# A change to a kernel

A Trainium2 kernel in raw Bass. Each change is traced through the code before it is run; then its result is given, and at the end why.

## The inputs

From the reference program:

~~~python
kernel_name = 'mk_perceiver_d1_seqx_r8_2c7224'
~~~

The reference program's inputs, by name, type and shape:

~~~text
x: float32 [64, 64, 128]
ctx_1024: float32 [64, 128, 128]
mask_Bx1x1xS2_ik0: int32 [64, 1, 1, 128]
L0_xattn_Wq: float32 [128, 128]
L0_xattn_bq: float32 [128]
L0_xattn_Wk: float32 [128, 128]
L0_xattn_bk: float32 [128]
L0_xattn_Wv: float32 [128, 128]
L0_xattn_bv: float32 [128]
L0_xattn_Wo: float32 [128, 128]
L0_xattn_bo: float32 [128]
L0_attn_Wq: float32 [128, 512]
L0_attn_Wk: float32 [128, 512]
L0_attn_Wv: float32 [128, 128]
L0_attn_Wg: float32 [128, 128]
L0_attn_Wgk1: float32 [128, 16]
L0_attn_Wgk2: float32 [16, 512]
L0_attn_bgk2: float32 [512]
L0_attn_Wo: float32 [128, 128]
L0_attn_gnw: float32 [32]
L0_ffn_router_w: float32 [128, 8]
L0_ffn_router_b: float32 [8]
L0_ffn_w1: float32 [8, 128, 1024]
L0_ffn_w2: float32 [8, 512, 128]
~~~

## The kernel

This version passes the check below. Parts that the changes do not touch are left out, as marked.

~~~python
from contextlib import ExitStack
import concourse.bass as bass
from concourse import mybir
F32 = mybir.dt.float32
BF16 = mybir.dt.bfloat16
I32 = mybir.dt.int32
ALU = mybir.AluOpType
ACT = mybir.ActivationFunctionType
AX = mybir.AxisListType
P = 128
B, SQ, D = 64, 64, 128
SK = 128
H, DH = 16, 8
EPS = 1e-5
SCALE = DH ** -0.5
MASKED = -1000000000.0
NT = B * SQ // P
NU = 4
ROW = 2 * D + 2
VW = 32
def cross_attention(nc, rows, xres, ident, wts, slots, x, ctx_in, mask, Wq, bq, Wk, bk, Wv, bv, Wo, bo, ident_in, heads_in):
# ... lines 22 to 24 left out
    with ExitStack() as ctx:
        def sb(name, shape, dt=F32):
            return ctx.enter_context(nc.sbuf_tensor(name, shape, dt))
# ... lines 28 to 38 left out
        halfs = sb("halfs", [P, 1])
# ... lines 40 to 42 left out
        stats, aggr, veps, rstd = sb("stats", [P, 2, 6]), sb("aggr", [P, 2, 2]), sb("veps", [P, 2]), sb("rstd", [P, 2])
        xn = sb("xn", [P, 2, D])
        xt = sb("xt", [P, 2, 384])
# ... lines 46 to 54 left out
        S = [psum("S0"), psum("S1")]
# ... lines 56 to 70 left out
        def run(eng, step, tail):
            for i in range(3):
                step(i, i % 2)
            with eng.Fori(3, NT - 3, 2) as i:
                step(i, 1)
                step(i + 1, 0)
            for i in range(NT - 3, NT):
                step(i, i % 2)
            tail(NT)
        def from_(i, k):
            return not isinstance(i, int) or i >= k
        def has(i, k):
            return not isinstance(i, int) or i + k < NT
# ... lines 84 to 86 left out
        def _(sp):
            def load(i, p):
                sp.dma_start(xres[:, bass.ds(i, 1), :], x_t[bass.ds(i, 1)].rearrange("n p d -> p n d")).then_inc(tile_in[p], 16)
                sp.dma_start(cin[:, p], ctx_t[bass.ds(i, 1)].rearrange("n k b d -> k (n b) d")).then_inc(tile_in[p], 16)
                sp.dma_start(mki[0:1, p, :], mask_t[bass.ds(i, 1)].rearrange("n a c -> (n a) c")).then_inc(tile_in[p], 16)
# ... lines 92 to 96 left out
            with sp.Fori(2, NT - 1, 2) as i:
                for p in range(2):
                    sp.wait_ge(s["turned"], i + p - 1)
# ... lines 100 to 109 left out
        def _(pool):
            nc.gpsimd.memset(mki[:, :, :], 0).then_inc(ones_set, 1)
            nc.gpsimd.memset(halfs[:, :], -0.5).then_inc(ones_set, 1)
# ... lines 113 to 115 left out
            def power(i, p):
                pool.wait_ge(s["veps_ready"], i + 1)
                nc.gpsimd.tensor_tensor(rstd[:, p:p + 1], veps[:, p:p + 1], halfs[:, :], ALU.pow).then_inc(s["rstd_ready"], 1)
            def prepare(i, p):
                pool.wait_ge(tile_in[p], 48 * (half(i, p) + 1))
                if from_(i, 2):
                    pool.wait_ge(s["logits_ready"], NU * (i - 1))
                pool.wait_ge(s["stats_ready"], i + 1)
                pool.wait_ge(s["xn_ready"], i + 1)
                nc.gpsimd.tensor_tensor(xres[:, bass.ds(i, 1), :], xres[:, bass.ds(i, 1), :],
                                        bor[:, :].rearrange("p (n d) -> p n d", n=1), ALU.add).then_inc(s["residual_ready"], 1)
                nc.gpsimd.tensor_scalar(mkb[:, p, :], mki[:, p, :], MASKED, None, ALU.mult).then_inc(s["mask_ready"], 1)
            def spread(i, p):
                pool.wait_ge(s["q_out"], i + 1)
                if from_(i, 2):
                    pool.wait_ge(s["logits_ready"], NU * (i - 1))
                for b in range(2):
                    if b and from_(i, 1) and has(i, 1):
                        power(i + 1, 1 - p)
                    nc.gpsimd.tensor_tensor(
# ... lines 136 to 138 left out
                        ALU.mult).then_inc(s["q_spread"], 1)
# ... lines 140 to 147 left out
            nc.gpsimd.memset(wts["pad"][:, 2 * D:2 * D + 1].bitcast(I32), 1 << 20).then_inc(ones_set, 1)
# ... lines 149 to 157 left out
        def _(act):
# ... lines 159 to 172 left out
            def evacuate(i, u):
# ... lines 174 to 177 left out
                nc.scalar.activation(pts[:, u, :], PT[u % 2][:, :], ACT.Copy).then_inc(s["pt_out"], 1)
            def turned_out(i, p):
                act.wait_ge(s["turned"], i + 1)
                if from_(i, 2):
                    act.wait_ge(s["q_ready"], i - 1)
                nc.scalar.activation(xt[:, p, :], TB[:, 0:384], ACT.Copy).then_inc(s["turned_out"], 1)
            def k_out(i, p):
                act.wait_ge(s["kv_ready"], i + 1)
                if from_(i, 2):
                    act.wait_ge(s["logits_ready"], NU * (i - 1))
# ... lines 188 to 193 left out
            def ot_out(i):
                act.wait_ge(s["ot_ready"], i + 1)
                if from_(i, 1):
                    act.wait_ge(s["y_ready"], i)
                nc.scalar.activation(ot[:, :, :, :], KO[0:64, 256:512].rearrange("p (b t q) -> p t b q", b=2, t=2),
                                     ACT.Copy).then_inc(s["ot_out"], 1)
            def o_out(i):
# ... lines 201 to 203 left out
                nc.scalar.activation(osum[:, :], OB[:, :], ACT.Copy).then_inc(s["osum_ready"], 1)
            def step(i, p):
# ... lines 206 to 225 left out
            def tail(i):
                exp(i - 1, 3)
                evacuate(i - 1, 2)
                ot_out(i - 2)
                evacuate(i - 1, 3)
                o_out(i - 1)
                ot_out(i - 1)
# ... lines 233 to 237 left out
        def _(dve):
            def unit(i, u):
                n = NU * i + u
                lg = S[u % 2][:, :].rearrange("p (c k) -> p c k", k=SK)
                dve.wait_ge(s["logits_ready"], n + 1)
# ... lines 243 to 246 left out
                nc.vector.tensor_tensor(dif[:, u, :].rearrange("p (c k) -> p c k", k=SK), lg,
                                        mx[:, u % 2, :].rearrange("p (c a) -> p c a", a=1).broadcast_to([P, 4, SK]),
                                        ALU.subtract).then_inc(s["dif_ready"], 1)
            def norm(i, p):
                dve.wait_ge(tile_in[p], 48 * (half(i, p) + 1))
                xin = xres[:, bass.ds(i, 1), :]
                nc.vector.bn_stats(stats[:, p, :], xin.rearrange("p n d -> p (n d)")).then_inc(s["stats_ready"], 1)
                dve.wait_ge(s["stats_ready"], i + 1)
            def aggregate(i, p):
                nc.vector.bn_aggr(aggr[:, p, :], stats[:, p, :]).then_inc(s["aggr_ready"], 1)
                dve.wait_ge(s["aggr_ready"], i + 1)
                nc.vector.tensor_scalar(veps[:, p:p + 1], aggr[:, p, 1:2], EPS, None, ALU.add).then_inc(s["veps_ready"], 1)
            def scale(i, p):
                dve.wait_ge(s["rstd_ready"], i + 1)
                if from_(i, 2):
                    dve.wait_ge(s["turned"], i - 1)
                nc.vector.tensor_scalar(xn[:, p, :].rearrange("p (n d) -> p n d", n=1), xres[:, bass.ds(i, 1), :],
                                        aggr[:, p, 0:1], rstd[:, p:p + 1], ALU.subtract, ALU.mult).then_inc(s["xn_ready"], 1)
            def kv_out(i, p):
# ... lines 266 to 268 left out
                for b in range(2):
                    nc.vector.tensor_tensor(vx[:, p, b, :, 0:16],
                                            VY[:, P * b:P * b + P].rearrange("p (j w) -> p j w", j=8),
                                            bvr[:, :].rearrange("p (j w) -> p j w", j=8), ALU.add).then_inc(s["kv_out"], 1)
            def divide(i):
                dve.wait_ge(s["o_turned"], i + 1)
                if from_(i, 1):
                    dve.wait_ge(s["ot_ready"], i)
                nc.vector.reciprocal(rc[:, :].rearrange("p (b u j) -> p b u j", b=2, j=2), o_ps[:, :, :, :, 16]).then_inc(s["rc_ready"], 1)
                dve.wait_ge(s["rc_ready"], i + 1)
                for t in range(2):
                    r = slice(64 * t, 64 * t + 64)
                    for b in range(2):
                        nc.vector.tensor_tensor(on[r, b, :].rearrange("p (u j d) -> p u j d", u=NU, j=2), o_ps[r, b, :, :, 8 * t:8 * t + 8],
                                                rc[r, 8 * b:8 * b + 8].rearrange("p (u j a) -> p u j a", j=2, a=1).broadcast_to([64, NU, 2, 8]),
                                                ALU.mult).then_inc(s["on_ready"], 1)
            def add(i):
                dve.wait_ge(s["y_ready"], i + 1)
                dve.wait_ge(s["residual_ready"], i + 1)
                nc.vector.tensor_tensor(xres[:, bass.ds(i, 1), :], VY[:, 256:384].rearrange("p (n d) -> p n d", n=1),
                                        xres[:, bass.ds(i, 1), :], ALU.add).then_inc(s["x1_ready"], 1)
            def step(i, p):
# ... lines 291 to 306 left out
            def tail(i):
                add(i - 2)
                divide(i - 1)
                add(i - 1)
# ... lines 311 to 319 left out
        def _(pe):
            def logits(i, u, p):
# ... lines 322 to 337 left out
                last.then_inc(s["logits_ready"], 1)
# ... lines 339 to 346 left out
            def values(i, u, p):
# ... lines 348 to 351 left out
                if u == 0 and from_(i, 1):
                    pe.wait_ge(s["on_ready"], 4 * i)
# ... lines 354 to 364 left out
            def turn(i, p):
                pe.wait_ge(s["xn_ready"], i + 1)
# ... lines 367 to 371 left out
                nc.tensor.transpose(TB[:, 256:384], xn[:, p, :], ident[:, :]).then_inc(s["turned"], 1)
            def keys_values(i, p):
                pe.wait_ge(s["turned_out"], i + 1)
# ... lines 375 to 386 left out
            def queries(i, p):
                pe.wait_ge(s["turned_out"], i + 1)
                nc.tensor.matmul(TB[:, 384:512], wq[:, :], xt[:, p, 256:384], start=True, stop=True).then_inc(s["q_ready"], 1)
            def output_divided(i):
                pe.wait_ge(s["on_ready"], 4 * (i + 1))
                pe.wait_ge(s["k_out"], (i + 3) if has(i, 2) else NT)
            def turn_output(i):
                for b in range(2):
                    last = nc.tensor.transpose(KO[0:64, 256 + b * P:384 + b * P], on[:, b, :], ident[:, :])
                last.then_inc(s["ot_ready"], 1)
            def project(i):
                pe.wait_ge(s["ot_out"], i + 1)
                pe.wait_ge(s["kv_out"], 2 * (i + 4) if has(i, 3) else 2 * NT)
# ... lines 400 to 404 left out
                last.then_inc(s["y_ready"], 1)
            def step(i, p):
# ... lines 407 to 434 left out
            def tail(i):
                output_divided(i - 2)
                turn_prob(i - 1, 2)
                turn_output(i - 2)
                values(i - 1, 0, 1)
                values(i - 1, 1, 1)
                turn_prob(i - 1, 3)
                values(i - 1, 2, 1)
                project(i - 2)
                values(i - 1, 3, 1)
                turn_sums(i - 1)
                output_divided(i - 1)
                turn_output(i - 1)
                project(i - 1)
            pe.wait_ge(const_in, 16 * NCONST)
            pe.wait_ge(ones_set, 4)
            turn(0, 0)
# ... lines 452 to 458 stand in the diff
    with ExitStack() as ctx:
        def sb(name, shape, dt=F32):
            return ctx.enter_context(nc.sbuf_tensor(name, shape, dt))
        def psum(name):
# ... lines 463 to 465 left out
        xt = sb("g_xt", [D, NB, 512])
        xs = sb("g_xs", [D, 512])
        low = sb("g_low", [LR + 1, NB, 512])
        val = sb("g_val", [P, NB, T4, P])
        silu = sb("g_silu", [P, NB, 512])
# ... lines 471 to 476 stand in the diff
        qg, ki, am = (sb("g_" + n, [P, 2, 512]) for n in ("qg", "ki", "am"))
        gneg, gmag = sb("g_gneg", [P, 512]), sb("g_gmag", [P, 512])
        sq, on, og = sb("g_sq", [P, 512]), sb("g_on", [P, 512]), sb("g_og", [P, 512])
        ms, meps, rms = sb("g_ms", [P, 16]), sb("g_meps", [P, 16]), sb("g_rms", [P, 16])
        halfs = sb("g_halfs", [P, 16])
        Z, Q, K, A, O, T, U, V = (psum("g" + n) for n in "ZQKAOTUV")
        s = {n: sem("g_" + n) for n in (
            "set_up", "x_kept", "stats_ready", "aggr_ready", "veps_ready", "rstd_ready", "xn_ready", "turned", "turned_out", "low_ready",
# ... lines 485 to 491 stand in the diff
            for c in range(3):
                step(c)
            with eng.Fori(3, NB - 2, 1) as c:
                step(c)
            step(NB - 2)
            step(NB - 1)
            tail(NB)
        def from_(c, k):
            return c >= k if isinstance(c, int) else k <= 3
        def has(c, k):
            return c + k < NB if isinstance(c, int) else k <= 2
        def cols(t, c):
            return t[:, bass.ds(c, 1), :].rearrange("p a n -> p (a n)")
        @block.gpsimd
        def _(pool):
            nc.gpsimd.memset(halfs[:, :], -0.5).then_inc(s["set_up"], 1)
            nc.gpsimd.memset(low[:, :, :], 1.0).then_inc(s["set_up"], 1)
            nc.gpsimd.memset(am[:, :, :], 0.0).then_inc(s["set_up"], 1)
            nc.gpsimd.memset(reset[:, :], 1.0).then_inc(s["set_up"], 1)
            pool.wait_ge(s["set_up"], 4)
            nc.gpsimd.memset(reset[:, 0:512:SQ], 0.0).then_inc(s["set_up"], 3)
            def keep(c):
                pool.wait_ge(s["turned_out"], c + 1)
                nc.gpsimd.tensor_copy(cols(xt, c), xs[:, :]).then_inc(s["x_kept"], 1)
            def power(c):
                pool.wait_ge(s["veps_ready"], c + 1)
                nc.gpsimd.tensor_tensor(rstd[:, :], veps[:, :], halfs[:, 0:T4], ALU.pow).then_inc(s["rstd_ready"], 1)
            def total(n, par):
                pool.wait_ge(s["log_ready"], n + 1)
                nc.gpsimd.tensor_tensor(neg[:, par, :], neg[:, par, :], mag[:, par, :], ALU.add).then_inc(s["tot_ready"], 1)
            def gate_total(c):
                pool.wait_ge(s["glog_ready"], c + 1)
                nc.gpsimd.tensor_tensor(gneg[:, :], gneg[:, :], gmag[:, :], ALU.add).then_inc(s["gsum_ready"], 1)
# ... lines 525 to 549 stand in the diff
                act.wait_ge(s["turned"], c + 1)
                if from_(c, 1):
                    act.wait_ge(s["v_ready"], c)
                    act.wait_ge(s["x_kept"], c)
                nc.scalar.activation(xs[:, :], T[:, :], ACT.Copy).then_inc(s["turned_out"], 1)
            def low_out(c):
                act.wait_ge(s["low_ready"], c + 1)
                nc.scalar.activation(low[0:LR, bass.ds(c, 1), :].rearrange("p a n -> p (a n)"), T[0:LR, :], ACT.Copy).then_inc(s["low_out"], 1)
            def v_out(c):
                act.wait_ge(s["v_ready"], c + 1)
                nc.scalar.activation(val[:, bass.ds(c, 1), :, :].rearrange("p a t n -> p (a t n)"), V[:, :], ACT.Copy).then_inc(s["v_out"], 1)
            def front(n, par):
                act.wait_ge(s["z_ready"], n + 1)
                if not isinstance(n, int) or n >= 2:
                    act.wait_ge(s["cum_ready"], n - 1)
                nc.scalar.activation(neg[:, par, :], Z[:, :], ACT.Relu, scale=-1.0)
                nc.scalar.activation(mag[:, par, :], Z[:, :], ACT.Abs).then_inc(s["mag_ready"], 1)
                act.wait_ge(s["mag_ready"], n + 1)
                nc.scalar.activation(mag[:, par, :], mag[:, par, :], ACT.Exp, scale=-1.0).then_inc(s["exp_ready"], 1)
                act.wait_ge(s["exp_ready"], n + 1)
                nc.scalar.activation(mag[:, par, :], mag[:, par, :], ACT.Ln, bias=1.0).then_inc(s["log_ready"], 1)
# ... lines 571 to 589 left out
            def o_out(c):
                act.wait_ge(s["o_ready"], HG * (c + 1))
                if from_(c, 1):
                    act.wait_ge(s["ot_ready"], c)
                    act.wait_ge(s["ms_ready"], c)
                nc.scalar.activation(on[:, :], O[:, :], ACT.Copy).then_inc(s["o_out"], 1)
                act.wait_ge(s["o_out"], c + 1)
                nc.scalar.activation(sq[:, :], on[:, :], ACT.Square).then_inc(s["sq_ready"], 1)
            def step(c):
                for h in range(HG):
                    n = HG * c + h
                    if h == 1 and has(c, 1):
                        low_out(c + 1)
                    if h == 3 and has(c, 1):
                        v_out(c + 1)
                    if h < 3 or has(c, 1):
                        back(n + 1, (h + 1) % 2)
                    if h == 0 and has(c, 1):
# ... lines 608 to 619 stand in the diff
            gate_front(0)
            v_out(0)
            gate_sigmoid(0)
            front(1, 1)
            back(0, 0)
            front(2, 0)
            run(act, step, lambda c: o_out(c - 1))
        @block.vector
        def _(dve):
            def norm(c):
                for t in range(T4):
                    last = nc.vector.bn_stats(stats[:, t, :], xres[:, bass.ds(c * T4 + t, 1), :].rearrange("p n d -> p (n d)"))
                last.then_inc(s["stats_ready"], 1)
                dve.wait_ge(s["stats_ready"], c + 1)
            def aggregate(c):
                for t in range(T4):
                    last = nc.vector.bn_aggr(aggr[:, t, :], stats[:, t, :])
                last.then_inc(s["aggr_ready"], 1)
                dve.wait_ge(s["aggr_ready"], c + 1)
                nc.vector.tensor_scalar(veps[:, :], aggr[:, :, 1], EPS, None, ALU.add).then_inc(s["veps_ready"], 1)
            def unit(n, par, c):
# ... lines 641 to 644 left out
                nc.vector.scalar_tensor_tensor(out=qg[:, par, :], in0=Q[:, :], scalar=DK ** -0.5, in1=decay[:, par, :],
                                               op0=ALU.mult, op1=ALU.mult).then_inc(s["qg_ready"], 1)
# ... lines 647 to 652 left out
                nc.vector.tensor_tensor(ki[:, par, :], K[:, :], grow[:, par, :], ALU.mult).then_inc(s["ki_ready"], 1)
            def scan(n, par):
# ... lines 655 to 657 left out
                nc.vector.tensor_tensor_scan(cum[:, par, :], reset[:, :], neg[:, par, :], 0.0, ALU.mult, ALU.add).then_inc(s["cum_ready"], 1)
            def mask(n, par):
                for b in range(2):
                    r = slice(b * SQ, b * SQ + SQ)
                    nc.vector.copy_predicated(am[r, par, :].rearrange("p (t i) -> p t i", t=T4)[:, :, r],
                                              wts["causal"][r, :].rearrange("p (a i) -> p a i", a=1).broadcast_to([SQ, T4, SQ]),
                                              A[r, 0:T4 * SQ].rearrange("p (t i) -> p t i", t=T4)).then_inc(s["am_ready"], 1)
            def make_silu(c):
                dve.wait_ge(s["gsig_ready"], c + 1)
                nc.vector.tensor_tensor(cols(silu, c), T[:, :], gneg[:, :], ALU.mult).then_inc(s["silu_ready"], 1)
            def mean_square(c):
                dve.wait_ge(s["sq_ready"], c + 1)
                nc.vector.tensor_reduce(ms[:, :], sq[:, :].rearrange("p (a v) -> p a v", v=DV), AX.X, ALU.add).then_inc(s["ms_ready"], 1)
                dve.wait_ge(s["ms_ready"], c + 1)
                nc.vector.tensor_scalar(meps[:, :], ms[:, :], 1.0 / DV, EPS, ALU.mult, ALU.add).then_inc(s["meps_ready"], 1)
            def over_rms(c):
                dve.wait_ge(s["rms_ready"], c + 1)
                nc.vector.tensor_tensor(on[:, :].rearrange("p (a v) -> p a v", v=DV), on[:, :].rearrange("p (a v) -> p a v", v=DV),
                                        rms[:, :].rearrange("p (a b) -> p a b", b=1).broadcast_to([P, 16, DV]),
                                        ALU.mult).then_inc(s["on_ready"], 1)
            def gate(c):
                dve.wait_ge(s["ot_ready"], c + 1)
                dve.wait_ge(s["silu_ready"], c + 1)
                if from_(c, 1):
                    dve.wait_ge(s["y_ready"], c)
                nc.vector.scalar_tensor_tensor(out=og[:, :], in0=U[:, :], scalar=wts["gnw"][:, :], in1=cols(silu, c),
                                               op0=ALU.mult, op1=ALU.mult).then_inc(s["og_ready"], 1)
            def add(c):
# ... lines 686 to 691 stand in the diff
                    dve.wait_ge(s["turned"], c)
                for t in range(T4):
                    last = nc.vector.tensor_scalar(xn[:, t:t + 1, :], xres[:, bass.ds(c * T4 + t, 1), :],
                                                   aggr[:, t, 0:1], rstd[:, t:t + 1], ALU.subtract, ALU.mult)
                last.then_inc(s["xn_ready"], 1)
# ... lines 697 to 702 stand in the diff
                    if h > 0 or from_(c, 1):
                        mask(n - 1, (h + 1) % 2)
                    if h == 0 and from_(c, 2):
# ... lines 706 to 711 stand in the diff
                        aggregate(c + 2)
                    if h == 2:
                        if has(c, 2):
                            scale(c + 2)
# ... lines 716 to 721 stand in the diff
                            add(c - 2)
            def tail(c):
                dve.wait_ge(s["a_ready"], HG * c)
# ... lines 725 to 736 stand in the diff
                norm(c)
                aggregate(c)
                scale(c)
            make_silu(0)
            scan(0, 0)
            run(dve, step, tail)
        @block.tensor
        def _(pe):
            def turn(c):
                pe.wait_ge(s["xn_ready"], c + 1)
                if from_(c, 1):
                    pe.wait_ge(s["silu_ready"], c)
                for t in range(T4):
                    last = nc.tensor.transpose(T[:, t * P:t * P + P], xn[:, t, :], ident[:, :])
                last.then_inc(s["turned"], 1)
            def gate_low_rank(c):
                pe.wait_ge(s["turned_out"], c + 1)
                nc.tensor.matmul(T[0:LR, :], wts["wgk1"][:, :], xs[:, :], start=True, stop=True).then_inc(s["low_ready"], 1)
            def gate_values(c):
                pe.wait_ge(s["low_out"], c + 1)
                nc.tensor.matmul(T[:, :], wts["wg"][:, :], xs[:, :], start=True, stop=True).then_inc(s["gate_ready"], 1)
                if from_(c, 4) or not isinstance(c, int):
                    pe.wait_ge(s["x2_ready"], c - 3)
# ... lines 760 to 766 left out
            def queries(n, c, h):
# ... lines 768 to 771 left out
                nc.tensor.matmul(Q[:, :], wts["wq"][:, h * P:h * P + P], cols(xt, c), start=True, stop=True).then_inc(s["q_ready"], 1)
            def keys(n, c, h):
# ... lines 774 to 779 left out
                nc.tensor.matmul(K[:, :], wts["wk"][:, h * P:h * P + P], cols(xt, c), start=True, stop=True).then_inc(s["k_ready"], 1)
# ... lines 781 to 799 left out
            def turn_output(c):
                pe.wait_ge(s["on_ready"], c + 1)
                if from_(c, 1):
                    pe.wait_ge(s["og_ready"], c)
                for t in range(T4):
                    last = nc.tensor.transpose(U[:, t * P:t * P + P], on[:, t * P:t * P + P], ident[:, :])
                last.then_inc(s["ot_ready"], 1)
            def project(c):
                pe.wait_ge(s["og_ready"], c + 1)
                pe.wait_ge(s["v_out"], c + 4 if not isinstance(c, int) or c + 4 < NB else NB)
                if isinstance(c, int) and c >= NB - 2:
                    pe.wait_ge(s["x2_ready"], c)
                for t in range(T4):
                    last = nc.tensor.matmul(V[:, t * P:t * P + P], og[:, t * P:t * P + P], wts["wo"][:, :], start=True, stop=True)
                last.then_inc(s["y_ready"], 1)
            def step(c):
# ... lines 816 to 839 left out
            def tail(c):
                products(HG * c - 1, 1)
                outputs(HG * c - 2, 0, c - 1, 2)
                outputs(HG * c - 1, 1, c - 1, 3)
                turn_output(c - 2)
                project(c - 2)
                turn_output(c - 1)
                project(c - 1)
            pe.wait_ge(s["set_up"], NSET)
# ... lines 849 to 858 left out
            run(pe, step, tail)
def experts(nc, rows, xres, ident, wts, slots, out):
    NE, F = 8, 512
    NS = (B * SQ + NE * (P - 1)) // P
    FC = F // P
    DEEP = 6
    NB, T4 = NT // 4, 4
    out_rows = out.rearrange("b s d -> (b s) d")
    slot_rows = slots.rearrange("(n p) w -> n p w", p=P)
    with ExitStack() as ctx:
        def sb(name, shape, dt=F32):
            return ctx.enter_context(nc.sbuf_tensor(name, shape, dt))
        def psum(name):
# ... lines 872 to 880 stand in the diff
        cnt, inc = sb("e_cnt", [P, NE, NT]), sb("e_inc", [P, NE, NT])
        num, base = sb("e_num", [P, NE]), sb("e_base", [P, NE])
        numi = sb("e_numi", [P, NE], I32)
        ends, ones = sb("e_ends", [P, NE]), sb("e_ones", [P, NE])
        start = sb("e_start", [P, NT, NE])
        below = sb("e_below", [P, NS, NE])
        who, whoi = sb("e_who", [P, NS]), sb("e_whoi", [P, NS], I32)
        sx = sb("e_sx", [P, DEEP, ROW])
        sxt = sb("e_sxt", [D, 2, P])
        act_a, act_h, act_t = sb("e_a", [P, 2, F]), sb("e_h", [P, 2, F]), sb("e_t", [P, 2, FC, P])
        fin = sb("e_fin", [P, DEEP, D])
# ... lines 892 to 898 stand in the diff
        sx_in, stored = ([sem(f"e_{n}{b}") for b in range(DEEP)] for n in ("sx_in", "stored"))
        block = ctx.enter_context(nc.Block())
        def run(eng, step, tail):
            for j in range(DEEP):
                step(j, j, 0)
            with eng.Fori(1, (NS - 1) // DEEP, 1) as r:
                for b in range(DEEP):
                    step(r * DEEP + b, b, r)
            for j in range(NS - (NS - 1) % DEEP - 1, NS):
                step(j, j % DEEP, j // DEEP)
            tail(NS)
        def from_(j, k):
            return j >= k if isinstance(j, int) else True
        def has(j, k):
            return j + k < NS if isinstance(j, int) else True
        @block.sync
        def _(sp):
            def load(j, b, r):
                if from_(j, DEEP):
                    sp.wait_ge(stored[b], 16 * r)
                sp.dma_start(sx[:, b, :], slot_rows[bass.ds(j, 1)].rearrange("n p w -> (n p) w")).then_inc(sx_in[b], 16)
            sp.wait_ge(s["scattered"], 16 * NT)
# ... lines 921 to 935 stand in the diff
                nc.gpsimd.indirect_dma_start(out=slots, out_offset=bass.IndirectOffsetOnAxis(ap=posi[:, t:t + 1], axis=0),
                                             in_=rows[:, t, :], in_offset=None).then_inc(s["scattered"], 16)
            held = pool.alloc_register("last_token")
            pool.reg_mov(held, B * SQ - 1)
            last_token = pool.snap(held, min_val=0, max_val=B * SQ - 1)
            def store(j, b, r):
                pool.wait_ge(s["fin_ready"], j + 1)
                pool.sem_inc(s["passed"], 1)
                nc.gpsimd.indirect_dma_start(
                    out=out_rows, out_offset=bass.IndirectOffsetOnAxis(ap=sx[:, b, 2 * D:2 * D + 1].bitcast(I32), axis=0),
                    in_=fin[:, b, :], in_offset=None, bounds_check=last_token, oob_is_err=False).then_inc(stored[b], 16)
            def all_stored(j):
                for b in range(DEEP):
                    pool.wait_ge(stored[b], 16 * ((NS - b + DEEP - 1) // DEEP))
            run(pool, store, all_stored)
        @block.scalar
# ... lines 952 to 960 stand in the diff
            def turned_out(j, p):
                act.wait_ge(s["sx_turned"], j + 1)
                if from_(j, 2):
                    act.wait_ge(s["h_ready"], j - 1)
                nc.scalar.activation(sxt[:, p, :], XT[:, 0:P], ACT.Copy).then_inc(s["sx_out"], 1)
# ... lines 966 to 970 left out
            def at_out(j, p):
                act.wait_ge(s["at_ready"], j + 1)
                if from_(j, 2):
                    act.wait_ge(s["y_ready"], j - 1)
                nc.scalar.activation(act_t[:, p, :, :], AT[:, :].rearrange("p (c k) -> p c k", c=FC), ACT.Copy).then_inc(s["at_out"], 1)
            def step(j, b, r):
                p = b % 2
                if has(j, 1):
                    turned_out(j + 1, 1 - p)
                if from_(j, 1):
                    at_out(j - 1, 1 - p)
                silu(j, p)
            turned_out(0, 0)
# ... lines 984 to 1004 stand in the diff
                ins.then_inc(s["chain"], 1)
                dve.wait_ge(s["chain"], done[0])
            def over(ap, shape):
                return ap.broadcast_to(shape)
            dve.wait_ge(wts["ffn_loaded"], 16 * len(wts["ffn_weights"]))
            dve.wait_ge(s["logits_ready"], NB)
            then(nc.vector.tensor_tensor(lg[:, :, :], LG[:, 0:NT * NE].rearrange("p (t e) -> p t e", e=NE),
                                         over(wts["rb"][:, :].rearrange("p (a e) -> p a e", a=1), [P, NT, NE]), ALU.add))
            then(nc.vector.tensor_reduce(mx[:, :], lg[:, :, :], AX.X, ALU.max))
            nc.vector.tensor_tensor(dif[:, :, :], lg[:, :, :], over(mx[:, :].rearrange("p (t a) -> p t a", a=1), [P, NT, NE]),
                                    ALU.subtract).then_inc(s["route"], 3)
            dve.wait_ge(s["route"], 3)
            then(nc.vector.scalar_tensor_tensor(out=eq[:, :, :], in0=dif[:, :, :], scalar=0.0,
                                                in1=over(wts["order"][:, :].rearrange("p (a e) -> p a e", a=1), [P, NT, NE]),
                                                op0=ALU.is_equal, op1=ALU.mult))
            then(nc.vector.tensor_reduce(first[:, :], eq[:, :, :], AX.X, ALU.min))
            nc.vector.tensor_tensor(hot[:, :, :], over(first[:, :].rearrange("p (t a) -> p t a", a=1), [P, NT, NE]),
                                    over(wts["order"][:, :].rearrange("p (a e) -> p a e", a=1), [P, NT, NE]),
                                    ALU.is_equal).then_inc(s["route"], 1)
            dve.wait_ge(s["exp_ready"], 1)
            then(nc.vector.tensor_reduce(ssum[:, :], ex[:, :, :], AX.X, ALU.add))
            then(nc.vector.reciprocal(rows[:, :, 2 * D + 1], ssum[:, :]))
            dve.wait_ge(s["ranks_ready"], 1)
            then(nc.vector.tensor_copy(cnt[:, :, :], LG[:, 256:512].rearrange("p (t e) -> p e t", e=NE)))
            then(nc.vector.tensor_tensor_scan(inc[:, :, :].rearrange("p e t -> p (e t)"), wts["again"][:, :],
                                              cnt[:, :, :].rearrange("p e t -> p (e t)"), 0.0, ALU.mult, ALU.add))
            then(nc.vector.tensor_scalar(numi[:, :], inc[:, :, NT - 1], float(P - 1), None, ALU.add))
            then(nc.vector.tensor_scalar(numi[:, :], numi[:, :], 7, None, ALU.arith_shift_right))
            then(nc.vector.tensor_copy(num[:, :], numi[:, :]))
            then(nc.vector.tensor_tensor_scan(ends[:, :], ones[:, :], num[:, :], 0.0, ALU.mult, ALU.add))
            then(nc.vector.tensor_tensor(base[:, :], ends[:, :], num[:, :], ALU.subtract))
# ... lines 1036 to 1045 left out
            nc.vector.tensor_scalar(whoi[:, :], who[:, :], float(NE - 1), None, ALU.min).then_inc(s["who_ready"], 1)
            def gate(j, p):
# ... lines 1048 to 1050 left out
                nc.vector.tensor_tensor(act_h[:, p, :], HG[p][:, :], act_a[:, p, :], ALU.mult).then_inc(s["act_ready"], 1)
            def finish(j, b, r):
                dve.wait_ge(s["y_ready"], j + 1)
# ... lines 1054 to 1056 left out
                nc.vector.scalar_tensor_tensor(out=fin[:, b, :], in0=Y[:, 0:D], scalar=sx[:, b, 2 * D + 1:2 * D + 2],
                                               in1=sx[:, b, D:2 * D], op0=ALU.mult, op1=ALU.add).then_inc(s["fin_ready"], 1)
            def step(j, b, r):
# ... lines 1060 to 1062 left out
            def tail(j):
                finish(j - 2, (NS - 2) % DEEP, (NS - 2) // DEEP)
                finish(j - 1, (NS - 1) % DEEP, (NS - 1) // DEEP)
            run(dve, step, tail)
        @block.tensor
        def _(pe):
# ... lines 1069 to 1084 stand in the diff
            nc.tensor.matmul(LG[:, 0:256], wts["before"][:, :], hot[:, :, :].rearrange("p t e -> p (t e)"), start=True, stop=True)
            nc.tensor.matmul(LG[:, 256:512], wts["all"][:, :], hot[:, :, :].rearrange("p t e -> p (t e)"),
                             start=True, stop=True).then_inc(s["ranks_ready"], 1)
            pe.wait_ge(s["who_ready"], 1)
            def turn(j, b, r):
# ... lines 1090 to 1092 left out
                nc.tensor.transpose(XT[:, 0:P], sx[:, b, 0:D], ident[:, :]).then_inc(s["sx_turned"], 1)
            def up(j, p):
                e = pe.value_load(whoi[0:1, bass.ds(j, 1)], min_val=0, max_val=NE - 1)
# ... lines 1096 to 1098 left out
                nc.tensor.matmul(HA[p][:, :], sxt[:, p, :], wts["w1"][:, bass.ds(e, 1), 0:F].rearrange("p a f -> p (a f)"),
                                 start=True, stop=True)
                nc.tensor.matmul(HG[p][:, :], sxt[:, p, :], wts["w1"][:, bass.ds(e, 1), F:2 * F].rearrange("p a f -> p (a f)"),
# ... lines 1102 to 1109 left out
            def down(j, p):
# ... lines 1111 to 1117 left out
                last.then_inc(s["y_ready"], 1)
            def step(j, b, r):
# ... lines 1120 to 1127 left out
            def tail(j):
                down(j - 2, (NS - 2) % 2)
                turn_act(j - 1, (NS - 1) % 2)
                down(j - 1, (NS - 1) % 2)
            turn(0, 0, 0)
            run(pe, step, tail)
def layer(nc, t, out):
    NE, F = 8, 512
    NS = (B * SQ + NE * (P - 1)) // P
    slots = nc.dram_tensor("slots", (NS * P, ROW), F32).ap()
    with ExitStack() as ctx:
        def sb(name, shape, dt=F32):
            return ctx.enter_context(nc.sbuf_tensor(name, shape, dt))
        rows = sb("rows", [P, NT, ROW])
        xres = rows[:, :, D:2 * D]
        ident = sb("ident", [P, P])
        wts = {"wq": sb("a_wq", [D, 512]), "wk": sb("a_wk", [D, 512]), "wv": sb("a_wv", [D, P]), "wg": sb("a_wg", [D, P]),
               "wo": sb("a_wo", [P, D]), "wgk1": sb("a_wgk1", [D, 16]), "wgk2": sb("a_wgk2", [17, 512]), "gnw": sb("a_gnw", [P, 1]),
               "causal": sb("causal", [P, SQ], I32), "w1": sb("w1", [D, NE, 2 * F]), "w2": sb("w2", [P, NE, F // P, D]),
               "rw": sb("rw", [D, NE]), "rb": sb("rb", [P, NE]), "order": sb("order", [P, NE]), "again": sb("again", [P, NE * NT]),
               "before": sb("before", [P, P]), "all": sb("all", [P, P]), "tiles": sb("tiles", [P, NS]),
# ... lines 1149 to 1156 left out
        wts["ffn_weights"] = [(wts["rw"][:, :], t["L0_ffn_router_w"]),
                              (wts["rb"][:, :], t["L0_ffn_router_b"].rearrange("(a n) -> a n", a=1).broadcast_to([P, NE]))]
        wts["ffn_weights"] += [(wts[k][:, :], t[k]) for k in ("order", "again", "before", "all", "tiles", "token")]
        wts["ffn_weights"] += [(wts["w1"][:, 2 * e:2 * e + 2, :], t["L0_ffn_w1"][2 * e:2 * e + 2].rearrange("e d f -> d e f"))
                               for e in range(NE // 2)]
        wts["ffn_weights"] += [(wts["w2"][:, 4 * e:4 * e + 4, :, :].rearrange("p e c n -> p (e c) n"),
                                t["L0_ffn_w2"][4 * e:4 * e + 4].rearrange("e (c p) n -> p (e c) n", p=P)) for e in range(NE // 4)]
        for n in ("attn_loaded", "ffn_loaded", "cleared"):
# ... lines 1165 to 1171 stand in the diff
    import concourse.bacc as bacc
    from concourse.bass_utils import run_bass_kernel_spmd as launch
    f = np.float32
    p, q, e = np.arange(P)[:, None], np.arange(P)[None, :], np.arange(8)[None, :]
    ns = (B * SQ + 8 * (P - 1)) // P
    arrays = {n: np.ascontiguousarray(a) for n, a in inputs.items()}
    arrays["ident"] = np.eye(P, dtype=f)
# ... lines 1179 to 1191 left out
    out = nc.dram_tensor("out_0_dram", (B, SQ, D), F32, kind="ExternalOutput").ap()
    layer(nc, t, out)
    return launch(nc, [feeds], core_ids=[0]).results[0]["out_0_dram"]
~~~

## The check

Each version is built for the chip and then run in the instruction-level simulator with its race detector on. The run must end, and the outputs must be finite and agree with the reference within bounds. A version can fail by a data race, a semaphore race, a deadlock, NaN or inf, wrong values, a read of memory that it has not written, or a refusal by the build. The simulator fills memory that was never written with NaN and refuses most reads of bytes that still belong to an earlier tile.

## Change 1, to the kernel above

~~~diff
--- before.py
+++ after.py
@@ -452,7 +452,7 @@
             keys_values(0, 0)
             queries(0, 0)
             run(pe, step, tail)
-def linear_attention(nc, xres, ident, wts):
+def linear_attention(nc, rows, xres, ident, wts):
     HG, DK, DV, LR = 4, 128, 32, 16
     NB = B * SQ // 512
     T4 = 512 // P
@@ -471,6 +471,8 @@
         stats, aggr = sb("g_stats", [P, T4, 6]), sb("g_aggr", [P, T4, 2])
         veps, rstd = sb("g_veps", [P, T4]), sb("g_rstd", [P, T4])
         xn = sb("g_xn", [P, T4, D])
+        n_stats, n_aggr = sb("n_stats", [P, T4, 6]), sb("n_aggr", [P, T4, 2])
+        n_veps, n_rstd = sb("n_veps", [P, T4]), sb("n_rstd", [P, T4])
         reset = sb("g_reset", [P, 512])
         neg, mag = (sb("g_" + n, [P, 2, 512]) for n in ("neg", "mag"))
         cum, grow, decay = (sb("g_" + n, [P, 2, 512]) for n in ("cum", "grow", "decay"))
@@ -485,7 +487,8 @@
             "low_out", "v_ready", "v_out", "gate_ready", "gmag_ready", "gexp_ready", "glog_ready", "gsum_ready", "gsig_ready",
             "silu_ready", "z_ready", "mag_ready", "exp_ready", "log_ready", "tot_ready", "cum_ready", "grow_ready",
             "decay_ready", "q_ready", "k_ready", "qg_ready", "ki_ready", "a_ready", "am_ready", "o_ready", "o_out", "sq_ready",
-            "ms_ready", "meps_ready", "rms_ready", "on_ready", "ot_ready", "og_ready", "y_ready", "x2_ready")}
+            "ms_ready", "meps_ready", "rms_ready", "on_ready", "ot_ready", "og_ready", "y_ready", "x2_ready",
+            "n_stats_ready", "n_aggr_ready", "n_veps_ready", "n_rstd_ready", "n_xn_ready")}
         NSET = 7
         block = ctx.enter_context(nc.Block())
         def run(eng, step, tail):
@@ -525,25 +528,35 @@
             def rms_power(c):
                 pool.wait_ge(s["meps_ready"], c + 1)
                 nc.gpsimd.tensor_tensor(rms[:, :], meps[:, :], halfs[:, :], ALU.pow).then_inc(s["rms_ready"], 1)
+            def next_power(c):
+                pool.wait_ge(s["n_veps_ready"], c + 1)
+                nc.gpsimd.tensor_tensor(n_rstd[:, :], n_veps[:, :], halfs[:, 0:T4], ALU.pow).then_inc(s["n_rstd_ready"], 1)
+            def tail(c):
+                next_power(c - 3)
+                rms_power(c - 1)
+                next_power(c - 2)
+                next_power(c - 1)
             def step(c):
                 for h in range(HG):
+                    if h == 2 and from_(c, 3):
+                        next_power(c - 3)
+                    if h == 2 and has(c, 1):
+                        gate_total(c + 1)
+                    if h == 0 or has(c, 1):
+                        total(HG * c + h + 3, (h + 1) % 2)
                     if h == 3 and from_(c, 1):
                         rms_power(c - 1)
-                    if h == 0 or has(c, 1):
-                        total(HG * c + h + 3, (h + 1) % 2)
                     if h == 0 and has(c, 1):
                         keep(c + 1)
                     if h == 1 and has(c, 2):
                         power(c + 2)
-                    if h == 2 and has(c, 1):
-                        gate_total(c + 1)
             power(0)
             power(1)
             keep(0)
             gate_total(0)
             for n in range(3):
                 total(n, n % 2)
-            run(pool, step, lambda c: rms_power(c - 1))
+            run(pool, step, tail)
         @block.scalar
         def _(act):
             def turned_out(c):
@@ -608,12 +621,12 @@
                         turned_out(c + 1)
                     if h == 2 and from_(c, 1):
                         o_out(c - 1)
-                    if h == 0 or has(c, 1):
-                        front(n + 3, (h + 1) % 2)
                     if h == 2 and has(c, 1):
                         gate_front(c + 1)
                     if h == 3 and has(c, 1):
                         gate_sigmoid(c + 1)
+                    if h == 0 or has(c, 1):
+                        front(n + 3, (h + 1) % 2)
             turned_out(0)
             low_out(0)
             front(0, 0)
@@ -686,6 +699,22 @@
                 dve.wait_ge(s["y_ready"], c + 1)
                 xb = xres[:, bass.ds(c * T4, T4), :]
                 nc.vector.tensor_tensor(xb, V[:, :].rearrange("p (t n) -> p t n", t=T4), xb, ALU.add).then_inc(s["x2_ready"], 1)
+            def next_norm(c):
+                for t in range(T4):
+                    last = nc.vector.bn_stats(n_stats[:, t, :], xres[:, bass.ds(c * T4 + t, 1), :].rearrange("p n d -> p (n d)"))
+                last.then_inc(s["n_stats_ready"], 1)
+            def next_aggregate(c):
+                for t in range(T4):
+                    last = nc.vector.bn_aggr(n_aggr[:, t, :], n_stats[:, t, :])
+                last.then_inc(s["n_aggr_ready"], 1)
+                dve.wait_ge(s["n_aggr_ready"], c + 1)
+                nc.vector.tensor_scalar(n_veps[:, :], n_aggr[:, :, 1], EPS, None, ALU.add).then_inc(s["n_veps_ready"], 1)
+            def next_scale(c):
+                dve.wait_ge(s["n_rstd_ready"], c + 1)
+                for t in range(T4):
+                    last = nc.vector.tensor_scalar(rows[:, bass.ds(c * T4 + t, 1), 0:D], xres[:, bass.ds(c * T4 + t, 1), :],
+                                                   n_aggr[:, t, 0:1], n_rstd[:, t:t + 1], ALU.subtract, ALU.mult)
+                last.then_inc(s["n_xn_ready"], 1)
             def scale(c):
                 dve.wait_ge(s["rstd_ready"], c + 1)
                 if from_(c, 1):
@@ -697,6 +726,10 @@
             def step(c):
                 for h in range(HG):
                     n = HG * c + h
+                    if h == 0 and from_(c, 3):
+                        dve.wait_ge(s["x2_ready"], c - 2)
+                    if h == 1 and from_(c, 3):
+                        dve.wait_ge(s["n_stats_ready"], c - 2)
                     if h < 3 or has(c, 1):
                         scan(n + 1, (h + 1) % 2)
                     unit(n, h % 2, c)
@@ -706,6 +739,10 @@
                         over_rms(c - 2)
                     if h == 2 and from_(c, 2):
                         gate(c - 2)
+                    if h == 0 and from_(c, 3):
+                        next_norm(c - 3)
+                    if h == 1 and from_(c, 3):
+                        next_aggregate(c - 3)
                     if h == 0 and has(c, 2):
                         norm(c + 2)
                     if h == 1 and has(c, 2):
@@ -716,6 +753,8 @@
                         if from_(c, 1):
                             mean_square(c - 1)
                     if h == 3:
+                        if from_(c, 3):
+                            next_scale(c - 3)
                         if has(c, 1):
                             make_silu(c + 1)
                         if from_(c, 2):
@@ -725,12 +764,27 @@
                 dve.wait_ge(s["o_ready"], HG * c - 2)
                 mask(HG * c - 1, 1)
                 over_rms(c - 2)
+                dve.wait_ge(s["x2_ready"], c - 2)
+                next_norm(c - 3)
+                dve.wait_ge(s["n_stats_ready"], c - 2)
+                next_aggregate(c - 3)
                 gate(c - 2)
                 mean_square(c - 1)
+                next_scale(c - 3)
                 add(c - 2)
                 over_rms(c - 1)
+                dve.wait_ge(s["x2_ready"], c - 1)
+                next_norm(c - 2)
+                dve.wait_ge(s["n_stats_ready"], c - 1)
+                next_aggregate(c - 2)
                 gate(c - 1)
+                next_scale(c - 2)
                 add(c - 1)
+                dve.wait_ge(s["x2_ready"], c)
+                next_norm(c - 1)
+                dve.wait_ge(s["n_stats_ready"], c)
+                next_aggregate(c - 1)
+                next_scale(c - 1)
             dve.wait_ge(s["set_up"], NSET)
             dve.wait_ge(wts["attn_loaded"], 16 * len(wts["attn_weights"]))
             for c in range(2):
@@ -872,9 +926,7 @@
             return ctx.enter_context(nc.psum_tensor(name, [P, 512], F32))
         def sem(name):
             return ctx.enter_context(nc.semaphore(name))
-        stats, aggr = sb("e_stats", [P, T4, 6]), sb("e_aggr", [P, T4, 2])
-        veps, rstd, halfs = sb("e_veps", [P, T4]), sb("e_rstd", [P, T4]), sb("e_halfs", [P, T4])
-        xt = sb("e_xt", [D, 512])
+        xt = sb("e_xt", [D, 2, 512])
         lg, dif, ex, eq, hot = (sb("e_" + n, [P, NT, NE]) for n in ("lg", "dif", "ex", "eq", "hot"))
         mx, ssum, first, pos = (sb("e_" + n, [P, NT]) for n in ("mx", "ssum", "first", "pos"))
         posi = sb("e_posi", [P, NT], I32)
@@ -892,7 +944,7 @@
         XT, AT, Y, LG = psum("eXT"), psum("eAT"), psum("eY"), psum("eLG")
         HA, HG = [psum("eHA0"), psum("eHA1")], [psum("eHG0"), psum("eHG1")]
         s = {n: sem("e_" + n) for n in (
-            "set_up", "stats_ready", "aggr_ready", "veps_ready", "rstd_ready", "xn_ready", "turned", "turned_out",
+            "set_up", "turned", "turned_out",
             "logits_ready", "route", "exp_ready", "ranks_ready", "chain", "sorted", "scattered", "rest_in", "who_ready",
             "sx_turned", "sx_out", "h_ready", "silu_ready", "act_ready", "at_ready", "at_out", "y_ready", "fin_ready",
             "passed")}
@@ -921,15 +973,10 @@
             run(sp, load, lambda j: None)
         @block.gpsimd
         def _(pool):
-            nc.gpsimd.memset(halfs[:, :], -0.5).then_inc(s["set_up"], 1)
             nc.gpsimd.memset(ones[:, :], 1.0).then_inc(s["set_up"], 1)
-            pool.wait_ge(s["set_up"], 2)
-            for c in range(NB):
-                pool.wait_ge(s["veps_ready"], c + 1)
-                nc.gpsimd.tensor_tensor(rstd[:, :], veps[:, :], halfs[:, :], ALU.pow).then_inc(s["rstd_ready"], 1)
             pool.wait_ge(wts["ffn_loaded"], 16 * len(wts["ffn_weights"]))
             nc.gpsimd.tensor_copy(rows[:, :, 2 * D:2 * D + 1].bitcast(I32).rearrange("p t a -> p (t a)"), wts["token"][:, :]).then_inc(s["set_up"], 1)
-            pool.wait_ge(s["set_up"], 3)
+            pool.wait_ge(s["set_up"], 2)
             pool.wait_ge(wts["cleared"], 16)
             pool.wait_ge(s["sorted"], 1)
             for t in range(NT):
@@ -952,9 +999,9 @@
         def _(act):
             for c in range(NB):
                 act.wait_ge(s["turned"], c + 1)
-                if c:
-                    act.wait_ge(s["logits_ready"], c)
-                nc.scalar.activation(xt[:, :], XT[:, :], ACT.Copy).then_inc(s["turned_out"], 1)
+                if c >= 2:
+                    act.wait_ge(s["logits_ready"], c - 1)
+                nc.scalar.activation(xt[:, c % 2, :], (XT, AT)[c % 2][:, :], ACT.Copy).then_inc(s["turned_out"], 1)
             act.wait_ge(s["route"], 3)
             nc.scalar.activation(ex[:, :, :], dif[:, :, :], ACT.Exp).then_inc(s["exp_ready"], 1)
             act.preload_act_table_set("silu_and_others")
@@ -984,21 +1031,6 @@
             run(act, step, lambda j: at_out(j - 1, (NS - 1) % 2))
         @block.vector
         def _(dve):
-            for c in range(NB):
-                for t in range(T4):
-                    last = nc.vector.bn_stats(stats[:, t, :], xres[:, c * T4 + t, :])
-                last.then_inc(s["stats_ready"], 1)
-                dve.wait_ge(s["stats_ready"], c + 1)
-                for t in range(T4):
-                    last = nc.vector.bn_aggr(aggr[:, t, :], stats[:, t, :])
-                last.then_inc(s["aggr_ready"], 1)
-                dve.wait_ge(s["aggr_ready"], c + 1)
-                nc.vector.tensor_scalar(veps[:, :], aggr[:, :, 1], EPS, None, ALU.add).then_inc(s["veps_ready"], 1)
-                dve.wait_ge(s["rstd_ready"], c + 1)
-                for t in range(T4):
-                    last = nc.vector.tensor_scalar(rows[:, c * T4 + t, 0:D], xres[:, c * T4 + t, :], aggr[:, t, 0:1],
-                                                   rstd[:, t:t + 1], ALU.subtract, ALU.mult)
-                last.then_inc(s["xn_ready"], 1)
             done = [0]
             def then(ins):
                 done[0] += 1
@@ -1069,16 +1101,16 @@
             pe.wait_ge(wts["ffn_loaded"], 16 * len(wts["ffn_weights"]))
             for c in range(NB + 1):
                 if c < NB:
-                    pe.wait_ge(s["xn_ready"], c + 1)
-                    if c:
-                        pe.wait_ge(s["turned_out"], c)
+                    if c >= 2:
+                        pe.wait_ge(s["turned_out"], c - 1)
                     for t in range(T4):
-                        last = nc.tensor.transpose(XT[:, t * P:t * P + P], rows[:, c * T4 + t, 0:D], ident[:, :])
+                        last = nc.tensor.transpose((XT, AT)[c % 2][:, t * P:t * P + P], rows[:, c * T4 + t, 0:D], ident[:, :])
                     last.then_inc(s["turned"], 1)
-                if c < NB:
-                    pe.wait_ge(s["turned_out"], c + 1)
+                if c:
+                    pe.wait_ge(s["turned_out"], c)
                     for t in range(T4):
-                        last = nc.tensor.matmul(LG[:, (c * T4 + t) * NE:(c * T4 + t + 1) * NE], xt[:, t * P:t * P + P],
+                        tile = (c - 1) * T4 + t
+                        last = nc.tensor.matmul(LG[:, tile * NE:(tile + 1) * NE], xt[:, (c - 1) % 2, t * P:t * P + P],
                                                 wts["rw"][:, :], start=True, stop=True)
                     last.then_inc(s["logits_ready"], 1)
             pe.wait_ge(s["route"], 4)
@@ -1165,7 +1197,7 @@
             wts[n] = ctx.enter_context(nc.semaphore(n))
         cross_attention(nc, rows, xres, ident, wts, slots, t["x"], t["ctx_1024"], t["mask_Bx1x1xS2_ik0"],
                         *(t["L0_xattn_" + n] for n in ("Wq", "bq", "Wk", "bk", "Wv", "bv", "Wo", "bo")), t["ident"], t["heads"])
-        linear_attention(nc, xres, ident, wts)
+        linear_attention(nc, rows, xres, ident, wts)
         experts(nc, rows, xres, ident, wts, slots, out)
 def kernel(**inputs):
     import numpy as np
~~~

### Trace

1. Hunks in order.
 - `linear_attention` takes `rows`.
 - New SBUF `n_stats`, `n_aggr`, `n_veps`, `n_rstd`, and five `n_*` semaphores.
 - Pool: `next_power` and a `tail` are added. In `step`, `gate_total` moves ahead of `total`, and `rms_power` behind it.
 - ACT: `front` moves behind `gate_front` and `gate_sigmoid`.
 - DVE: `next_norm`, `next_aggregate`, `next_scale`, placed in `step` and `tail`. They write `rows[:, .., 0:D]`.
 - Experts: `e_stats`, `e_aggr`, `e_veps`, `e_rstd`, `e_halfs` go; `e_xt` becomes [D, 2, 512]; three `set_up`-era pool lines and the `rstd` loop go; the waits on `set_up` fall from 2 and 3 to 2.
 - ACT and PE router loops alternate the banks `XT` and `AT`.
 - The DVE norm loop in experts goes.
 - The call passes `rows`.

2. Space in `linear_attention`. The persistent tensors that can be formed come to about 94152 bytes per partition (rows 33024, w1 32768, w2 16384, the rest small, pad and token guessed at 1160). The `g_` tensors give 67584 for xt, xs, low, val, silu; 2208 for the norm set; 2048 for reset; 20480 for neg to decay; 12288 for qg, ki, am; 4096 + 6144 + 256 for the rest: 115104. The new ones are 96 + 32 + 16 + 16 = 160. Total 209416 against about 208 KiB. Some allocation lines are left out, so the total is not exact, but the growth is 160 bytes and leaves about 3,400 by this count. Experts grows by about 1.9 KB on a much smaller set. Semaphores: 45 + 5 = 50 here.

3. Trips of the linear block: NB = 8, so c = 0, 1, 2, a loop over 3..5, then 6, 7. `from_(c, 3)` in the loop is `3 <= 3`, true. Step 3 h=0 waits `x2_ready >= 1`; `add(0)` ran at step 2 h=3. Step 5 waits for 3, given by `add(2)` in step 4. Tail, c = 8: waits 6, 7, 8, each after `add(5)`, `add(6)`, `add(7)`. These close.

4. Could `n_stats` be read or overwritten early? `next_aggregate(c-3)` follows `wait_ge(s["n_stats_ready"], c - 2)`. Its `bn_aggr` is waited for through `n_aggr_ready` before the next `next_norm`. `n_veps` is rewritten only after `next_scale` has waited for `n_rstd_ready`, which follows the pool read. `n_rstd` is rewritten by pool after `n_veps_ready`, which DVE raises behind the previous `next_scale`; the Trainium skill calls the VectorE queue strict FIFO, and the `n_aggr_ready` wait stands between. `n_aggr` is read by `next_scale`, and the next write is behind the wait on `n_stats_ready` for a `next_norm` that stands after that `next_scale`. No fault here.

5. Deadlock in the reordered pool and ACT steps? Pool step c: h0 `total(4c+3)`, `keep`; h1 `total(4c+4)`, `power(c+2)`; h2 `next_power(c-3)`, `gate_total(c+1)`, `total(4c+5)`; h3 `total(4c+6)`, `rms_power(c-1)`. ACT h2: `gate_front(c+1)`, `front(4c+5)`; h3: `gate_sigmoid(c+1)`, `front(4c+6)`. The orders match. `next_power(c-3)` needs `next_aggregate(c-3)` at DVE h1, behind `scan(4c+2)` and `over_rms(c-2)`; these need `total(4c+2)` and `rms_power(c-2)`, both of pool step c-1. `front(4c+6)` needs `cum_ready >= 4c+5`, from `scan(4c+4)` at the start of DVE h3. The PE `step` is left out, so whether `gate_values(c+1)` stands ahead of the Z matmul that needs `front(4c+5)` is not visible.
 Tail: pool `next_power(5)`, `rms_power(7)`, `next_power(6)`, `next_power(7)` against DVE `next_aggregate(5)`, `mean_square(7)`, `next_scale(5)`, `over_rms(7)`, `next_aggregate(6)`, `next_scale(6)`, `next_aggregate(7)`. The order agrees.

6. `rows` 0:D crosses from DVE in the linear block to PE in experts, with `n_xn_ready` never waited for. Only the boundary between two `nc.Block()` stands between. SBUF and PSUM addresses are already handed from one block's tensors to the next at that boundary, though the printed lines do not show how it waits. This stays a small doubt.

7. Router loops. PE c=2 waits `turned_out >= 1` and writes `XT`, whose copy of c=0 is then done. The matmul of c-1 waits `turned_out >= c`. ACT c=2 waits `logits_ready >= 1`, given in PE's iteration c=1; `xt` slot 0 is then free. At c=8, PE waits `turned_out >= 8`, so `XT` and `AT` are both copied out before `turn(0, 0, 0)`. ACT reads one bank while PE writes the other, so the collision rule is kept. LG receives `start=True` groups at disjoint columns; first_mm clears bits, not data.

8. Removed blocks in experts and the waits that left with them. PE lost `xn_ready`. Pool lost the `set_up >= 2` wait ahead of its `rstd` loop. DVE lost `stats_ready`, `aggr_ready` and `dve.wait_ge(s["rstd_ready"], c + 1)`. What else did this last one order? Pool ran `memset(ones)` with an increment, waited `set_up >= 2`, then computed `rstd` and raised `rstd_ready`. So DVE's wait also put `memset(ones)` before everything DVE did later.

9. Who reads `ones`? DVE: `tensor_tensor_scan(ends[:, :], ones[:, :], num[:, :], 0.0, ALU.mult, ALU.add)`. The DVE waits from the block's start to that line, all printed: `ffn_loaded` (weight DMAs), `logits_ready` (PE), `chain` (own), `route` (own), `exp_ready` (ACT), `ranks_ready` (PE). Does any reach pool? PE up to `ranks_ready` waits on `ffn_loaded`, `turned_out`, `route`. ACT up to `exp_ready` waits on `turned`, `logits_ready`, `route`. Pool's own increments before the scatter go only to `set_up`, and the waits on `set_up` that are printed in experts are pool's. The cut lines of DVE in experts, from 1036 on, come after the scan.

10. Could a block boundary close it? The memset is inside the experts block, as the scan is, so the boundary precedes both. In time the memset comes early and would normally finish first, so the values are probably right; but no semaphore orders a Pool write before a DVE read, and the engines run independently. That is a RAW pair with nothing between.

11. The copy of `token` into `rows[.., 2*D]` still has `set_up >= 2` on pool ahead of the scatter: ones 1, copy 1. It closes.

12. Weighing: the unordered pair on `e_ones` follows from printed lines on every schedule, and the race detector is on. The step order on PE and the block boundary are only doubts. The forecast is a data race on `ones`.

Verdict before the run: it fails with a data race (chance of passing: 6 in 100).

### Result

The version failed with a data race.

~~~text
RaceCondition: Single-core race (core 0)
READ(e_ones) without proper synchronization with prior op WRITE(e_ones) which is Pool instruction #249, but this READ is only synchronized with Pool instructions through #248.
Prior Instruction I-4270 :  PL Memset out=[dt.float32@e_ones_set:[[8, 128], [1, 8]]] mode=Const constant=1065353216  update:S[e_set_up]++1
Current Instruction I-4661 : DVE TensorScalarPtr wait:S[e_chain]>=11 out=[dt.float32@e_ends_set:[[8, 128], [1, 8]]] in=[dt.float32@e_ones_set:[[8, 128], [1, 8]], 0, dt.float32@e_num_set:[[8, 128], [1, 8]]] op0=AluOpType.mult reverse0=False op1=AluOpType.add reverse1=False apply_transpose=False is_tensor_scalar_addr=False is_scalar_tensor_tensor=True is_tensor_tensor_scan=True negate_second_output=False  update:S[e_chain]++1
~~~

## Trying a fix

Steps 8 to 10 found this fault: I-4270 is Pool's `ones` memset (#249), and I-4661 is the `ends` scan, whose `e_chain` wait of 11 is DVE's own. DVE must wait on `set_up` for 2, covering every increment of that semaphore.

~~~diff
--- before.py
+++ after.py
@@ -1040,4 +1040,5 @@
                 return ap.broadcast_to(shape)
             dve.wait_ge(wts["ffn_loaded"], 16 * len(wts["ffn_weights"]))
+            dve.wait_ge(s["set_up"], 2)
             dve.wait_ge(s["logits_ready"], NB)
             then(nc.vector.tensor_tensor(lg[:, :, :], LG[:, 0:NT * NE].rearrange("p (t e) -> p t e", e=NE),
~~~

The new wait puts Pool's memset before the scan on DVE. Both increments are counted, so none is left to race with the wait. Pool reaches the second after `ffn_loaded` alone, which DVE awaits too, so no cycle forms. PE's reads of `rows` precede `logits_ready` and raised no message. The remaining risk is a later fault hidden by this one, in cut lines or in the scatter, and it looks small. Chance of passing: 90 in 100.

The patched version passed the check.

The run confirms that the unordered read of `ones` is gone and that no further fault showed in the simulator; the patched version was not run on a chip. The patch cures the fault but adds more order than needed. A wait for 1 would cover the memset, since Pool's `token` copy raises `set_up` behind it on the same queue, while 2 also holds DVE's router work until Pool's `token` copy is done, so that overlap is given up. The printed lines show no other place to mend.

## Why change 1 failed

Before the change, DVE waited on `rstd_ready`. Pool raised it after issuing the memset and waiting for `set_up` at 2, so that wait also ordered the memset.

The message reports a read without proper synchronization, and the Trainium skill's architecture overview gives the rule behind it: engines run in parallel and synchronize only through semaphores. The missing order is therefore real on a chip. DVE would read stale bytes if Pool lagged, though the early memset probably finishes first (not run).

The trace in hindsight. The forecast was right. Steps 8 and 9 decided it: step 8 listed the waits that left with the removed block, and step 9 followed the remaining DVE waits back to their sources. Recounting finds one slip, without effect on the forecast: step 1 says that three `set_up`-era pool lines go beside the `rstd` loop, but only two go outright, `memset(halfs)` and the wait for 2, while the wait for 3 becomes a wait for 2. Step 2 rests on left-out allocation lines and a guess for pad and token; the run got past the build. Step 5 could not see the PE `step`, and step 6 could not see how a block boundary waits. The patched version keeps both arrangements, so the simulator accepts them. Step 10's "would normally finish first" is a timing guess that no run shows.

To carry over. When a removed block takes a cross-engine wait with it, list everything the signalling engine had finished before that signal, set-up memsets included. Then, for each such tile that the waiting engine still reads or overwrites, find something else that keeps the order.
